# A change to a kernel

A Trainium2 kernel in raw Bass. Each change is traced through the code before it is run; then its result is given, and at the end why.

## The inputs

From the reference program:

~~~python
kernel_name = 'mk_early_fusion_d1_tok_img1024_r4_8daf4b'
~~~

The reference program's inputs, by name, type and shape:

~~~text
x: float32 [32, 3, 96, 96]
txt: float32 [32, 32, 256]
L0_tok_ln1_g: float32 [768]
L0_tok_ln1_b: float32 [768]
L0_tok_W_proj: float32 [768, 256]
L0_tok_b_proj: float32 [256]
L0_tok_ln2_g: float32 [256]
L0_tok_ln2_b: float32 [256]
L0_tok_cls_token: float32 [1, 1, 256]
L0_tok_pos_emb: float32 [1, 37, 256]
L0_attn_q_w: float32 [16, 64, 256]
L0_attn_q_b: float32 [16, 1, 64]
L0_attn_k_w: float32 [16, 64, 256]
L0_attn_k_b: float32 [16, 1, 64]
L0_attn_v_w: float32 [16, 64, 256]
L0_attn_v_b: float32 [16, 1, 64]
L0_attn_l_w: float32 [256, 1024]
L0_attn_l_b: float32 [1, 256]
L0_ffn_w_g: float32 [256, 8]
L0_ffn_c_fc: float32 [8, 256, 1024]
L0_ffn_c_proj: float32 [8, 1024, 256]
~~~

## The kernel

This version passes the check below. Parts that the changes do not touch are left out, as marked.

~~~python
from contextlib import ExitStack
import concourse.bass as bass
from concourse import mybir
F32 = mybir.dt.float32
F32R = mybir.dt.float32r
BF16 = mybir.dt.bfloat16
I32 = mybir.dt.int32
U32 = mybir.dt.uint32
ALU = mybir.AluOpType
ACT = mybir.ActivationFunctionType
AX = mybir.AxisListType.X
BATCH, SEQ, D = 32, 69, 256
NPATCH, NTXT, PD = 36, 32, 768
HEADS, HD = 16, 64
NEXP, FF, TOPK = 8, 1024, 2
TOKENS = BATCH * SEQ
CAP = TOPK * 5 * TOKENS // (4 * NEXP)
CAP += CAP % 2
EPS = 1e-5
SCALE = HD ** -0.5
KD = D // 128
# ... lines 22 to 29 stand in the diff
GROUPS = BATCH // BPG
GT = BPG * SEQ
TPG = 3
TR = GT // TPG
TILES = GROUPS * TPG
NQKV = 3 * PAIRS
UNITS = 2 * BPG
UH = HEADS // 2
UP = UH // 2
ROW = D + 1 + NEXP
NSLOT = NEXP * CAP
XR = CAP // 6
XT = CAP // XR
# ... lines 43 to 59 stand in the diff
    def of(self, f):
        if self.k is None:
            return f(self.i)
        return self.k * (f(self.i + self.span) - f(self.i)) + f(self.i)
def sweep(eng, body, n, head, tail, span):
    for i in range(head):
        body(Step(i))
    with eng.Fori(0, (n - head - tail) // span) as k:
        for i in range(head, head + span):
            body(Step(i, k, span))
    for i in range(n - tail, n):
        body(Step(i))
def wait(eng, sem, step, f):
    assert step.k is None or f(step.i) >= 0
    if step.k is not None or f(step.i) > 0:
        eng.wait_ge(sem, step.of(f))
def wait_apart(eng, sem, step, f):
    wait(eng, sem, step, f)
    if step.k is not None:
        eng.nop(nofuse=True)
def bank_uses():
    order = [("xt", 0, c) for c in range(KD)] + [("qkv", 0, c) for c in range(NQKV)]
    for g in range(GROUPS + 1):
# ... lines 83 to 85 left out
def qkv_of(u):
    first = (0, 0, 5, 8, 12, 15, 19, 22, NQKV)
    return range(first[u], first[u + 1])
def group_uses(g, u):
# ... lines 90 to 95 left out
    if g + 1 < GROUPS:
        if u == 0:
            uses += [("xt", g + 1, c) for c in range(KD)]
        uses += [("qkv", g + 1, c) for c in qkv_of(u)]
    return uses
# ... lines 101 to 107 stand in the diff
        def sb(name, shape, dt=F32, stack=ctx):
            return stack.enter_context(nc.sbuf_tensor(name, shape, dt))
        def sem(name):
            return ctx.enter_context(nc.semaphore(name))
        pair = [ctx.enter_context(nc.psum_tensor(f"pair{i}", [128, 2, 512], F32)) for i in range(2)]
        shared = [ctx.enter_context(nc.psum_tensor(f"shared{i}", [128, 512], F32)) for i in range(2)]
        vt_ps = ctx.enter_context(nc.psum_tensor("vt_ps", [128, 512], F32))
        ct_ps = ctx.enter_context(nc.psum_tensor("ct_ps", [128, 512], F32))
        ident = sb("ident", [128, 128])
        rows = sb("rows", [TR, TILES, ROW])
        xg = [sb(f"xg{i}", [XR, XT, ROW]) for i in range(2)]
        pos_sb = sb("pos_sb", [TR, TPG, D])
# ... lines 120 to 122 left out
        half = sb("half", [128, TPG])
# ... lines 124 to 127 left out
        bmem = ctx.enter_context(ExitStack())
        wq_hi = sb("wq_hi", [128, KD, NQKV * 128], F32R, bmem)
        wq_lo = sb("wq_lo", [128, KD, NQKV * 128], F32R, bmem)
        wl_hi = sb("wl_hi", [128, PAIRS, D], F32R, bmem)
        wl_lo = sb("wl_lo", [128, PAIRS, D], F32R, bmem)
        qkv = [sb(f"qkv{i}", [128, NQKV, GT], F32, bmem) for i in range(2)]
        ctx_hi = sb("ctx_hi", [128, PAIRS, GT], F32R, bmem)
        ctx_lo = sb("ctx_lo", [128, PAIRS, GT], F32R, bmem)
# ... lines 136 to 157 stand in the diff
        wl_raw = flat0[:, 0:PAIRS * D].rearrange("p (k n) -> p k n", k=PAIRS)
        at = PAIRS * D
        wp_raw = flat0[:, at:at + KP * D].rearrange("p (k n) -> p k n", k=KP)
        at += KP * D
        patch = [flat0[:, at + i * PD:at + (i + 1) * PD] for i in range(2)]
        at += 2 * PD
# ... lines 164 to 166 left out
        with ExitStack() as smem:
            xT_hi = sb("xT_hi", [128, KD, GT], F32R, smem)
            xT_lo = sb("xT_lo", [128, KD, GT], F32R, smem)
            expo = [sb(f"expo{i}", [SEQ, UH, SEQ], F32, smem) for i in range(2)]
            vals = [sb(f"vals{i}", [SEQ, UH, HD], F32, smem) for i in range(2)]
            top = sb("top", [SEQ, UH], F32, smem)
            zsum = sb("zsum", [SEQ, UH], F32, smem)
            zinv = sb("zinv", [SEQ, UH], F32, smem)
            yT = sb("yT", [128, KD, GT], F32, smem)
            x2T = sb("x2T", [128, KD, GT], F32, smem)
            xn = sb("xn", [TR, TPG, D], F32, smem)
            h2 = sb("h2", [TR, TPG, D], F32, smem)
            n_stat = sb("n_stat", [TR, TPG, 6], F32, smem)
            n_mv = sb("n_mv", [TR, TPG, 2], F32, smem)
            n_rs = sb("n_rs", [TR, TPG], F32, smem)
            m_stat = sb("m_stat", [TR, TPG, 6], F32, smem)
            m_mv = sb("m_mv", [TR, TPG, 2], F32, smem)
            m_rs = sb("m_rs", [TR, TPG], F32, smem)
        bmem.close()
        with ExitStack() as cmem:
# ... lines 187 to 190 left out
            first = sb("first", [TR, TOPK, TILES], F32, cmem)
# ... lines 192 to 214 left out
            yrow = [sb(f"yrow{i}", [XR, XT, D], F32, cmem) for i in range(2)]
        s_const, s_wp, s_small, s_wll = (sem(n) for n in ("s_const", "s_wp", "s_small", "s_wll"))
        s_wql = [sem(f"s_wql{i}") for i in range(2)]
        s_patch = [sem(f"s_patch{i}") for i in range(2)]
        s_pos, s_ident, s_wq_lo2, s_x2c = (sem(n) for n in ("s_pos", "s_ident", "s_wq_lo2", "s_x2c"))
        s_chosen = sem("s_chosen")
# ... lines 221 to 227 stand in the diff
        s_z_ln, s_zmul = sem("s_z_ln"), sem("s_zmul")
        s_wq_hi, s_wq_lo, s_wl_hi, s_wl_lo = (sem(n) for n in ("s_wq_hi", "s_wq_lo", "s_wl_hi", "s_wl_lo"))
        s_full = [sem(f"s_full{i}") for i in range(2)]
        s_free = [sem(f"s_free{i}") for i in range(2)]
        s_h, s_n_ln, s_xn, s_xT_hi, s_xT_lo, s_qkv = (sem(n) for n in ("s_h", "s_n_ln", "s_xn", "s_xT_hi", "s_xT_lo", "s_qkv"))
        s_vt, s_score, s_top, s_sub, s_exp, s_zs, s_zi, s_val, s_ctx, s_c_hi, s_c_lo = (
            sem(n) for n in ("s_vt", "s_score", "s_top", "s_sub", "s_exp", "s_zs", "s_zi", "s_val", "s_ctx", "s_c_hi", "s_c_lo"))
        s_yT, s_h2, s_m_ln, s_x2, s_x2T, s_logit, s_h2_out = (
            sem(n) for n in ("s_yT", "s_h2", "s_m_ln", "s_x2", "s_x2T", "s_logit", "s_h2_out"))
        s_pool, s_masks, s_route, s_gap, s_egap, s_rank_ps, s_fill, s_sent = (
            sem(n) for n in ("s_pool", "s_masks", "s_route", "s_gap", "s_egap", "s_rank_ps", "s_fill", "s_sent"))
        s_fcl, s_pjl, s_fc_hi, s_fc_lo, s_pj_hi, s_pj_lo = (
            sem(n) for n in ("s_fcl", "s_pjl", "s_fc_hi", "s_fc_lo", "s_pj_hi", "s_pj_lo"))
        s_xg = [sem(f"s_xg{i}") for i in range(2)]
        s_xe, s_xe_hi, s_xe_lo, s_mid, s_gelu, s_act_hi, s_act_lo, s_y, s_yrow, s_added = (
            sem(n) for n in ("s_xe", "s_xe_hi", "s_xe_lo", "s_mid", "s_gelu", "s_act_hi", "s_act_lo", "s_y", "s_yrow", "s_added"))
        def use(kind, step, shift, c):
            bank = USE[(kind, step.i + shift, c)][0]
            return bank, lambda i: USE[(kind, i + shift, c)][1]
        def f32(ap):
            return ap.bitcast(F32)
        def piece(st):
            c = st.of(lambda i: (i - 2) * PIECE)
            return slice(c, c + PIECE) if st.k is None else bass.ds(c, PIECE)
        block = ctx.enter_context(nc.Block())
        @block.sync
        def _(sp):
            sp.dma_start(wp_raw, w_proj.rearrange("(k p) n -> p k n", p=128)).then_inc(s_wp, 16)
            sp.dma_start(patch[0], patches[0]).then_inc(s_patch[0], 16)
# ... lines 257 to 259 left out
            sp.dma_start(g2_sb[:, :], ln2_g.broadcast_to([128, D])).then_inc(s_small, 16)
            sp.dma_start(b2_sb[:, :], ln2_b.broadcast_to([128, D])).then_inc(s_small, 16)
            sp.dma_start(zb_sb[:, :], b_proj.broadcast_to([128, D])).then_inc(s_small, 16)
            sp.dma_start(patch[1], patches[1]).then_inc(s_patch[1], 16)
# ... lines 264 to 310 stand in the diff
                sp.dma_start(out_tile[:, bass.ds(g * TPG, TPG), :], h2[:, :, :]).then_inc(s_h2_out, 16)
            def load_fc(e):
                sp.dma_start(raw_fc[:, :, :], c_fc[e].rearrange("o (k p) n -> p (o k) n", p=128)).then_inc(s_fcl, 16)
            def load_pj(e):
                sp.dma_start(raw_pj[:, :, :], c_proj[e].rearrange("o (k p) n -> p (o k) n", p=128)).then_inc(s_pjl, 16)
            def load_slots(e, p):
                sp.dma_start(xg[p][:, :, :],
                             slots_dram[bass.ds(e * CAP, CAP), :].rearrange("(t p) n -> p t n", p=XR))\
                  .then_inc(s_xg[p], 16)
            bank, n = USE[("logit", GROUPS - 1, 0)]
            sp.wait_ge(s_full[bank], n)
            sp.wait_ge(s_c_lo, UNITS * GROUPS)
            sp.wait_ge(s_free[0], USE[("logit", GROUPS - 1, 0)][1] - 1)
            load_fc(slice(0, 1))
            load_pj(slice(0, 1))
            sp.wait_ge(s_sent, 16 * TOPK * TILES)
            load_slots(0, 0)
            def stage_d(st):
                if st.i + 1 < NEXP:
                    nxt = st.of(lambda i: i + 1)
                    if st.i >= 1:
                        wait_apart(sp, s_added, st, lambda i: 16 * XT * i)
                    load_slots(nxt, (st.i + 1) % 2)
                    wait_apart(sp, s_fc_lo, st, lambda i: 4 * (i + 1))
                    load_fc(bass.ds(nxt, 1))
                    wait_apart(sp, s_pj_lo, st, lambda i: 4 * (i + 1))
                    load_pj(bass.ds(nxt, 1))
            sweep(sp, stage_d, NEXP, 1, 1, 2)
            sp.wait_ge(s_h2_out, 16 * GROUPS)
            sp.wait_ge(s_added, 16 * XT * NEXP)
        @block.gpsimd
        def _(pool):
            pool.memset(half[:, :], -0.5).then_inc(s_half, 1)
            pool.memset(pos_sb[:, :, :], 0.0).then_inc(s_pool, 1)
# ... lines 345 to 355 left out
                      allow_small_or_imprecise_dtypes=True).then_inc(s_masks, 1)
            pool.iota(base[:, :, :], pattern=[[CAP, NEXP], [0, TOPK * TILES]], base=FAR, channel_multiplier=0,
                      allow_small_or_imprecise_dtypes=True).then_inc(s_masks, 1)
# ... lines 359 to 364 stand in the diff
                if st.i >= 2:
                    p = st.i % 2
                    wait(pool, s_zn, st, lambda i: i - 1)
                    pool.tensor_tensor(z_row[p][:, :], z_row[p][:, :], g2_sb[:, :], ALU.mult).then_inc(s_zmul, 1)
                    wait(pool, s_zmul, st, lambda i: i - 1)
                    pool.tensor_tensor(z_row[p][:, :], z_row[p][:, :], b2_sb[:, :], ALU.add).then_inc(s_zrow, 1)
                if 1 <= st.i <= PT:
                    root(z_rs[:, :], st, s_z_ln, lambda i: 3 * i, s_z_rs)
                if st.i in PIECES:
                    w = piece(st)
# ... lines 375 to 390 stand in the diff
                    pool.wait_ge(s_pool, 3)
                pool.dma_start(slots_dram[bass.ds(e * CAP, CAP), :].rearrange("(t p) n -> p t n", p=XR),
                               xg[1][:, :, :]).then_inc(s_fill, 16)
            def root_in(st, shift):
                root(n_rs[:, :], st, s_n_ln, lambda i: 3 * (i + shift + 1), s_n_rs)
            def root_mid(st, shift):
                root(m_rs[:, :], st, s_m_ln, lambda i: 3 * (i + shift + 1), s_m_rs)
                g = st.of(lambda i: i + shift)
                wait_apart(pool, s_x2, st, lambda i: i + shift + 1)
                dst = rows[:, g * TPG:(g + 1) * TPG, 0:D] if st.k is None else rows[:, bass.ds(g * TPG, TPG), 0:D]
                pool.tensor_copy(dst, xn[:, :, :]).then_inc(s_x2c, 1)
            def stage_b(st):
                if st.i + 1 < GROUPS:
                    root_in(st, 1)
                if st.i + 2 < GROUPS:
                    add_positions(st, 2)
# ... lines 407 to 416 stand in the diff
            pool.wait_ge(s_masks, 8)
            pool.wait_ge(s_fill, 16 * NEXP)
            pool.wait_ge(s_x2c, GROUPS)
            pool.wait_ge(s_route, ROUTED)
            for n in range(TOPK * TILES):
                pool.indirect_dma_start(slots_dram, bass.IndirectOffsetOnAxis(ap=slot_ix[:, n:n + 1].bitcast(U32), axis=0),
                                        rows[:, n % TILES, :], None, bounds_check=NSLOT - 1, oob_is_err=False)\
                    .then_inc(s_sent, 16)
            def stage_d(st):
                p = st.i % 2
                wait(pool, s_added, st, lambda i: 16 * XT * i)
                if st.i == 0:
                    pool.wait_ge(s_h2_out, 16 * GROUPS)
                for t in range(XT):
                    wait_apart(pool, s_yrow, st, lambda i: XT * i + t + 1)
                    pool.indirect_dma_start(out, bass.IndirectOffsetOnAxis(ap=xg[p][:, t, D:D + 1].bitcast(U32), axis=0),
                                            yrow[p][:, t, :], None, bounds_check=TOKENS - 1, oob_is_err=False,
                                            compute_op=ALU.add).then_inc(s_added, 16)
            sweep(pool, stage_d, NEXP, 1, 1, 2)
        @block.scalar
        def _(act):
            act.wait_ge(s_wp_s, KP)
            act.activation(wp_hi, wp_g[:, :, :], ACT.Copy).then_inc(s_wp_hi, 1)
            def stage_a(st):
                if st.i < PT:
                    p = st.i % 2
                    wait(act, s_pT, st, lambda i: i + 1)
                    wait(act, s_z, st, lambda i: i - 1)
                    for h in range(2):
                        act.activation(pT_hi[p][:, 3 * h:3 * h + 3, :],
                                       pair[p][:, h, 0:384].rearrange("p (k n) -> p k n", k=3), ACT.Copy)\
                            .then_inc(s_pT_hi, 1)
                if st.i in PIECES:
# ... lines 450 to 460 stand in the diff
                act.activation(qkv[(st.i + shift) % 2][:, c, :], shared[bank][:, 0:GT], ACT.Identity,
                               bias=bq_sb[:, c:c + 1]).then_inc(s_free[bank], 1)
            def put_xT(st, shift):
                for c in range(KD):
                    bank, nth = use("xt", st, shift, c)
                    wait(act, s_full[bank], st, nth)
                    act.activation(xT_hi[:, c, :], shared[bank][:, 0:GT], ACT.Copy).then_inc(s_xT_hi, 1)
# ... lines 468 to 472 left out
            def put_ctx(st, u):
                wait(act, s_ctx, st, lambda i: UNITS * i + u + 1)
                act.activation(ctx_hi[:, UP * (u % 2):UP * (u % 2 + 1), SEQ * (u // 2):SEQ * (u // 2 + 1)],
                               ct_ps[:, 0:UP * SEQ].rearrange("p (k n) -> p k n", k=UP), ACT.Copy)\
# ... lines 477 to 483 left out
            def put_x2T(st, shift):
                for c in range(KD):
                    bank, nth = use("x2t", st, shift, c)
                    wait(act, s_full[bank], st, nth)
                    act.activation(x2T[:, c, :], shared[bank][:, 0:GT], ACT.Copy).then_inc(s_free[bank], 1)
            act.wait_ge(s_const, 48)
            act.wait_ge(s_wl_lo, 2)
            put_xT(Step(0), 0)
            for c in range(NQKV):
                put_qkv(Step(0), 0, c)
            put_exp(Step(-1), UNITS - 1)
            def stage_b(st):
                more, before = st.i + 1 < GROUPS, st.i >= 1
# ... lines 497 to 518 left out
            def split_fc(st, shift, q):
# ... lines 520 to 522 left out
                act.activation(fc_hi[:, :, w], raw_fc[:, :, w], ACT.Copy).then_inc(s_fc_hi, 1)
            def split_pj(st, q):
                wait(act, s_pjl, st, lambda i: 16 * (i + 1))
                wait(act, s_y, st, lambda i: XT * i)
                w = slice(q * KF // 4, (q + 1) * KF // 4)
                act.activation(pj_hi[:, w, :], raw_pj[:, w, :], ACT.Copy).then_inc(s_pj_hi, 1)
# ... lines 529 to 551 left out
            sweep(act, stage_d, NEXP, 1, 1, 2)
        @block.vector
        def _(dve):
# ... lines 555 to 558 left out
            dve.tensor_copy(b1_wide, b1_sb[:, :].unsqueeze(2).broadcast_to([128, KP, 128])).then_inc(s_b1w, 1)
            dve.wait_ge(s_wp_hi, 1)
            dve.tensor_tensor(wp_lo, wp_g[:, :, :], f32(wp_hi), ALU.subtract).then_inc(s_wp_lo, 1)
            def norm_patches(st, shift):
                p = (st.i + shift) % 2
                wait(dve, s_patch[p], st, lambda i: 16 * ((i + shift) // 2 + 1))
                x = patch[p]
                for h in range(2):
                    stats = dve.bn_stats(a_stat[:, h, :], x[:, h * 384:(h + 1) * 384])
                stats.then_inc(s_a_ln, 1)
                wait_apart(dve, s_a_ln, st, lambda i: 3 * (i + shift) + 1)
                dve.bn_aggr(a_mv[:, :], a_stat[:, :, :].rearrange("p a b -> p (a b)")).then_inc(s_a_ln, 1)
                wait(dve, s_a_ln, st, lambda i: 3 * (i + shift) + 2)
                dve.tensor_scalar(a_rs[:, :], a_mv[:, 1:2], EPS, None, ALU.add).then_inc(s_a_ln, 1)
            def norm_patches_end(st, shift):
                p = (st.i + shift) % 2
                x = patch[p]
                wait(dve, s_a_rs, st, lambda i: i + shift + 1)
                dve.tensor_scalar(x, x, a_mv[:, 0:1], a_rs[:, 0:1], ALU.subtract, ALU.mult).then_inc(s_pn, 1)
            def low_patches(st):
                p = st.i % 2
                for h in range(2):
                    wait(dve, s_pT_hi, st, lambda i: 2 * i + h + 1)
                    dve.tensor_tensor(pT_lo[p][:, 3 * h:3 * h + 3, :],
                                      pair[p][:, h, 0:384].rearrange("p (k n) -> p k n", k=3),
                                      f32(pT_hi[p][:, 3 * h:3 * h + 3, :]), ALU.subtract).then_inc(s_pT_lo, 1)
            def norm_z(st):
# ... lines 586 to 592 stand in the diff
                wait_apart(dve, s_z_ln, st, lambda i: 3 * (i - 1) + 1)
                dve.bn_aggr(z_mv[:, :], z_stat[:, :]).then_inc(s_z_ln, 1)
                wait(dve, s_z_ln, st, lambda i: 3 * (i - 1) + 2)
                dve.tensor_scalar(z_rs[:, :], z_mv[:, 1:2], EPS, None, ALU.add).then_inc(s_z_ln, 1)
            def norm_z_end(st):
# ... lines 598 to 603 stand in the diff
            dve.tensor_tensor(zb_sb[:, :], zb_sb[:, :], vt_ps[:, 0:D], ALU.add).then_inc(s_zb, 1)
            dve.wait_ge(s_zb, 1)
            def stage_a(st):
                if st.i + 1 < PT:
# ... lines 608 to 610 left out
                if st.i < PT:
                    low_patches(st)
                if st.i + 1 < PT:
                    norm_patches_end(st, 1)
                if 1 <= st.i <= PT:
                    norm_z(st)
                if st.i in PIECES:
                    w = piece(st)
# ... lines 619 to 651 stand in the diff
                done.then_inc(s_xn, 1)
            def low_xT(st, shift):
                for c in range(KD):
                    bank, nth = use("xt", st, shift, c)
                    wait(dve, s_xT_hi, st, lambda i: KD * (i + shift) + c + 1)
                    dve.tensor_tensor(xT_lo[:, c, :], shared[bank][:, 0:GT], f32(xT_hi[:, c, :]), ALU.subtract)\
                        .then_inc(s_xT_lo, 1)
                    dve.wait_ge(s_xT_lo, st.of(lambda i: KD * (i + shift) + c + 1))
                    dve.sem_inc(s_free[bank], 1)
            def take_max(st, u):
                sc = pair[u % 2][0:SEQ, :, 0:UP * SEQ].rearrange("s e (q k) -> s e q k", k=SEQ)
# ... lines 663 to 668 left out
                dve.tensor_tensor(ex, sc, tp.unsqueeze(3).broadcast_to([SEQ, 2, UP, SEQ]), ALU.subtract)\
                    .then_inc(s_sub, 1)
            def weigh_values(st, u):
                wait(dve, s_exp, st, lambda i: UNITS * i + u + 1)
                dve.tensor_reduce(zsum[:, :], expo[u % 2][:, :, :], AX, ALU.add).then_inc(s_zs, 1)
# ... lines 674 to 678 left out
                zi = zinv[:, :].rearrange("s (e q) -> s q e", e=2).unsqueeze(3).broadcast_to([SEQ, UP, 2, HD])
                dve.tensor_tensor(vals[u % 2][:, :, :].rearrange("s (q e) d -> s q e d", e=2),
                                  vt_ps[0:SEQ, :].rearrange("s (q e d) -> s q e d", e=2, d=HD), zi, ALU.mult)\
                    .then_inc(s_val, 1)
            def low_ctx(st, u):
                at = (slice(None), slice(UP * (u % 2), UP * (u % 2 + 1)), slice(SEQ * (u // 2), SEQ * (u // 2 + 1)))
                wait(dve, s_c_hi, st, lambda i: UNITS * i + u + 1)
                dve.tensor_tensor(ctx_lo[at], ct_ps[:, 0:UP * SEQ].rearrange("p (k n) -> p k n", k=UP),
# ... lines 687 to 693 stand in the diff
                    wait(dve, s_full[bank], st, nth)
                    src = rows[:, g * TPG + a:g * TPG + b, 0:D] if st.k is None else rows[:, bass.ds(g * TPG + a, b - a), 0:D]
                    dve.tensor_tensor(h2[:, a:b, :], shared[bank][0:TR, 0:(b - a) * D].rearrange("p (t d) -> p t d", d=D),
                                      src, ALU.add).then_inc(s_free[bank], 1)
            def norm_mid(st, shift):
# ... lines 699 to 702 left out
                for t in range(TPG):
                    stats = dve.bn_stats(m_stat[:, t, :], h2[:, t, :])
                stats.then_inc(s_m_ln, 1)
                wait_apart(dve, s_m_ln, st, lambda i: 3 * (i + shift) + 1)
                for t in range(TPG):
                    stats = dve.bn_aggr(m_mv[:, t, :], m_stat[:, t, :])
                stats.then_inc(s_m_ln, 1)
                wait(dve, s_m_ln, st, lambda i: 3 * (i + shift) + 2)
                dve.tensor_scalar(m_rs[:, :], m_mv[:, :, 1], EPS, None, ALU.add).then_inc(s_m_ln, 1)
            def norm_mid_end(st, shift):
                wait(dve, s_m_rs, st, lambda i: i + shift + 1)
                for t in range(TPG):
                    done = dve.tensor_scalar(xn[:, t, :], h2[:, t, :], m_mv[:, t, 0:1], m_rs[:, t:t + 1],
                                             ALU.subtract, ALU.mult)
                done.then_inc(s_x2, 1)
# ... lines 718 to 728 stand in the diff
            def stage_b(st):
                more, before = st.i + 1 < GROUPS, st.i >= 1
                for u in range(UNITS):
                    if u == 0 and more:
                        norm_in(st, 1)
# ... lines 734 to 740 left out
                    elif more:
                        take_max(Step(st.i + 1, st.k, st.span), 0)
# ... lines 743 to 751 left out
            sweep(dve, stage_b, GROUPS, 1, 1, 2)
            last = Step(GROUPS)
# ... lines 754 to 762 left out
            bank, n = USE[("logit", GROUPS - 1, 0)]
# ... lines 764 to 767 left out
            src = logits[:, :, :]
            for k in range(TOPK):
# ... lines 770 to 775 left out
                if k == 0:
                    link(dve.scalar_tensor_tensor(rest[:, :, :], picked, -3.0e38, src, ALU.mult, ALU.add))
                    src = rest[:, :, :]
# ... lines 779 to 786 left out
            count = vt_ps[0:TR, 0:NEXP * TOPK * TILES]
            total = ct_ps[0:TR, 0:NEXP * TOPK * TILES]
            link(dve.tensor_tensor_scan(upto[:, :], restart[:, :, :].rearrange("p e j -> p (e j)"), total, 0.0,
                                        ALU.mult, ALU.add))
            link(dve.tensor_tensor(upto[:, :], upto[:, :], total, ALU.subtract))
            link(dve.tensor_tensor(rank[:, :], upto[:, :], count, ALU.add))
            every = "p e k t -> p (e k t)"
            link(dve.tensor_scalar(kept[:, :, :, :].rearrange(every), rank[:, :], float(CAP), None, ALU.is_lt))
            sl = slot[:, :, :].rearrange("p e j -> p (e j)")
            link(dve.tensor_tensor(rank[:, :], rank[:, :], base[:, :, :].rearrange("p e j -> p (e j)"), ALU.add))
            link(dve.scalar_tensor_tensor(sl, kept[:, :, :, :].rearrange(every), -float(FAR), rank[:, :], ALU.mult, ALU.add))
            link(dve.tensor_tensor(sl, sl, chosen[:, :, :, :].rearrange(every), ALU.mult))
            link(dve.tensor_reduce(slot_f[:, :], slot[:, :, :].rearrange("p e j -> p j e"), AX, ALU.add))
            link(dve.tensor_copy(slot_ix[:, :], slot_f[:, :]))
            link(dve.tensor_tensor(kept[:, :, :, :], kept[:, :, :, :], chosen[:, :, :, :], ALU.mult))
            for k in range(TOPK):
                link(dve.tensor_tensor(wgt[:, :, k, :], kept[:, :, k, :],
                                       prob[:, k, :].unsqueeze(1).broadcast_to([TR, NEXP, TILES]), ALU.mult))
            link(dve.tensor_tensor(rows[:, :, D + 1:], wgt[:, :, 0, :].rearrange("p e t -> p t e"),
                                   wgt[:, :, 1, :].rearrange("p e t -> p t e"), ALU.add))
            assert links[0] == ROUTED
            def low_fc(st, shift, q):
                wait(dve, s_fc_hi, st, lambda i: 4 * (i + shift) + q + 1)
                w = slice(q * FF // 4, (q + 1) * FF // 4)
                dve.tensor_tensor(fc_lo[:, :, w], raw_fc[:, :, w], f32(fc_hi[:, :, w]), ALU.subtract).then_inc(s_fc_lo, 1)
            def low_pj(st, q):
                wait(dve, s_pj_hi, st, lambda i: 4 * i + q + 1)
                w = slice(q * KF // 4, (q + 1) * KF // 4)
                dve.tensor_tensor(pj_lo[:, w, :], raw_pj[:, w, :], f32(pj_hi[:, w, :]), ALU.subtract).then_inc(s_pj_lo, 1)
            def low_xe(st, shift):
                for n in range(2 * KD):
                    c, h = n // 2, n % 2
                    w = slice(h * 3 * XR, (h + 1) * 3 * XR)
                    wait(dve, s_xe_hi, st, lambda i: 2 * KD * (i + shift) + n + 1)
                    dve.tensor_tensor(xe_lo[:, c, w], (vt_ps, ct_ps)[h][:, 0:3 * XR], f32(xe_hi[:, c, w]), ALU.subtract)\
                        .then_inc(s_xe_lo, 1)
            for q in range(4):
                low_fc(Step(0), 0, q)
            low_xe(Step(0), 0)
            def stage_d(st):
                p = st.i % 2
# ... lines 828 to 835 stand in the diff
                    wait(dve, s_gelu, st, lambda i: KF * i + f + 1)
                    if f == 0:
                        wait(dve, s_y, st, lambda i: XT * i)
                    dve.tensor_copy(act_hi[:, f, :], act_f[f % 2][:, :]).then_inc(s_act_hi, 1)
                    wait(dve, s_act_hi, st, lambda i: KF * i + f + 1)
                    dve.tensor_tensor(act_lo[:, f, :], act_f[f % 2][:, :], f32(act_hi[:, f, :]), ALU.subtract)\
# ... lines 842 to 845 left out
                for t in range(XT // 2):
                    if more:
                        low_fc(st, 1, t)
                    put_y(t)
                if more:
                    low_fc(st, 1, 3)
# ... lines 852 to 857 stand in the diff
            def three(dst, terms, n_max=None):
                last = len(terms) - 1
                for n, (l_hi, l_lo, r_hi, r_lo) in enumerate(terms):
                    pe.matmul(dst, l_hi, r_hi, start=(n == 0), stop=False)
# ... lines 862 to 868 left out
            def turn_patches(st, shift):
# ... lines 870 to 872 left out
                for k in range(KP):
                    done = pe.transpose(pair[p][:, k // 3, k % 3 * 128:(k % 3 + 1) * 128],
                                        patch[p][:, k * 128:(k + 1) * 128], ident[:, :])
                done.then_inc(s_pT, 1)
# ... lines 877 to 883 left out
            turn_patches(Step(0), 0)
            pe.wait_ge(s_wp_lo, 1)
            def stage_a(st):
                if st.i + 1 < PT:
# ... lines 888 to 894 stand in the diff
                return bank
            def taken(st, kind, shift, blocks):
                for bank in range(2):
                    mine = [c for c in blocks if USE[(kind, st.i + shift, c)][0] == bank]
                    if mine:
                        wait(pe, s_free[bank], st, lambda i: USE[(kind, i + shift, mine[-1])][1])
            def ready(st, kind, nxt, shift):
                if use(kind, st, shift, KD - 1)[0] != use(nxt, st, shift, 0)[0]:
                    taken(st, kind, shift, [KD - 1])
            def turn_x(st, shift):
                wait(pe, s_xn, st, lambda i: i + shift + 1)
                for c in range(KD):
                    bank = free(st, "xt", shift, c)
                    for t in range(TPG):
# ... lines 909 to 911 left out
            def project_qkv(st, shift, c):
# ... lines 913 to 915 left out
                w = slice(c * 128, (c + 1) * 128)
                three(shared[bank][:, 0:GT], [(wq_hi[:, k, w], wq_lo[:, k, w], xT_hi[:, k, :], xT_lo[:, k, :])
                                              for k in range(KD)]).then_inc(s_full[bank], 1)
            def turn_values(st, u):
# ... lines 920 to 923 left out
                for q, c in enumerate(blocks):
                    done = pe.transpose(vt_ps[0:SEQ, q * 128:(q + 1) * 128],
                                        qkv[st.i % 2][:, c, b * SEQ:(b + 1) * SEQ], ident[:, :])
                done.then_inc(s_vt, 1)
            def score(st, u):
                b, h = u // 2, u % 2
                s = slice(b * SEQ, (b + 1) * SEQ)
# ... lines 931 to 979 left out
            pe.wait_ge(s_z1, PT)
# ... lines 981 to 988 left out
            pe.wait_ge(s_wl_lo, 2)
            score(Step(0), 0)
            def stage_b(st):
# ... lines 992 to 1037 left out
            turn_slots(Step(0), 0)
            def stage_d(st):
                wait(pe, s_xe_lo, st, lambda i: 2 * KD * (i + 1))
                wait(pe, s_fc_lo, st, lambda i: 4 * (i + 1))
                for f in range(KF):
                    wait(pe, s_gelu, st, lambda i: KF * i + f - 1)
                    w = slice(f * 128, (f + 1) * 128)
# ... lines 1045 to 1049 left out
                for t in range(XT):
                    if t == XT // 2 and st.i + 1 < NEXP:
# ... lines 1052 to 1054 left out
                    wait(pe, s_yrow, st, lambda i: XT * i + t - 1)
                    r = slice(t * XR, (t + 1) * XR)
# ... lines 1057 to 1059 left out
            sweep(pe, stage_d, NEXP, 1, 1, 2)
def kernel(x, txt, L0_tok_ln1_g, L0_tok_ln1_b, L0_tok_W_proj, L0_tok_b_proj, L0_tok_ln2_g, L0_tok_ln2_b,
           L0_tok_cls_token, L0_tok_pos_emb, L0_attn_q_w, L0_attn_q_b, L0_attn_k_w, L0_attn_k_b,
           L0_attn_v_w, L0_attn_v_b, L0_attn_l_w, L0_attn_l_b, L0_ffn_w_g, L0_ffn_c_fc, L0_ffn_c_proj):
    import numpy as np
    import concourse.bacc as bacc
    from concourse.bass_utils import run_bass_kernel_spmd
    def blocks(w):
# ... lines 1068 to 1074 stand in the diff
    b_qkv = np.concatenate([np.stack([q, k], 1).reshape(2 * PAIRS, 128), v.reshape(PAIRS, 128)]).T
    inputs = dict(
        patches=p, txt=txt, ln1_g=np.asarray(L0_tok_ln1_g).reshape(KP, 128).T,
        ln1_b=np.asarray(L0_tok_ln1_b).reshape(KP, 128).T, w_proj=L0_tok_W_proj,
        b_proj=np.asarray(L0_tok_b_proj).reshape(1, D), ln2_g=np.asarray(L0_tok_ln2_g).reshape(1, D),
        ln2_b=np.asarray(L0_tok_ln2_b).reshape(1, D), cls=np.asarray(L0_tok_cls_token).reshape(1, D),
        pos=np.asarray(L0_tok_pos_emb).reshape(NPATCH + 1, D), w_qkv=w_qkv, b_qkv=b_qkv,
        w_l=np.asarray(L0_attn_l_w).T, b_l=np.asarray(L0_attn_l_b).reshape(KD, 128).T, w_g=L0_ffn_w_g,
# ... lines 1083 to 1085 left out
    for name, a in inputs.items():
        arrays[name] = np.ascontiguousarray(a)
        args[name] = nc.dram_tensor(name, arrays[name].shape, mybir.dt.from_np(arrays[name].dtype), kind="ExternalInput").ap()
    out = nc.dram_tensor("out", (TOKENS, D), F32, kind="ExternalOutput").ap()
    program(nc, **args, out=out)
    r = run_bass_kernel_spmd(nc, [arrays], core_ids=[0])
    return r.results[0]["out"].reshape(BATCH, SEQ, D)
~~~

## The check

Each version is built for the chip and then run in the instruction-level simulator with its race detector on. The run must end, and the outputs must be finite and agree with the reference within bounds. A version can fail by a data race, a semaphore race, a deadlock, NaN or inf, wrong values, a read of memory that it has not written, or a refusal by the build. The simulator fills memory that was never written with NaN and refuses most reads of bytes that still belong to an earlier tile. The race detector takes semaphore waits and drains, with what follows from them, as order. Queue order serves between TensorE's matmuls and transposes, except in the row-tile case below; on another engine it does not order a compute instruction's write after an earlier compute instruction's read, whatever the distance. It also counts as data races, when nothing orders them, two engines on one PSUM bank and 32-partition quadrant, reads included; two matmuls from different row tiles of one tiling mode into one bank and quadrant; and two Pool instructions in which different Q7 cores both read or both write the same 16 partitions, the cores being counted from each operand's start partition. A wait on an engine's compute instruction covers its earlier compute instructions. Most reads of SBUF or PSUM bytes last written under another tensor's name are refused, padding included.

## Change 1, to the kernel above

~~~diff
--- before.py
+++ after.py
@@ -22,8 +22,7 @@
 KP = PD // 128
 KF = FF // 128
 PAIRS = HEADS // 2
-NR = 4
-PT = NPATCH // NR
+PT = BATCH * NPATCH // 128
 PIECES = range(2, 8)
 PIECE = 3 * HEADS * HD // len(PIECES)
 BPG = 4
@@ -43,17 +42,19 @@
 HALVES = ((0, CAP // 2 + CAP // 2 % 2), (CAP // 2 + CAP // 2 % 2, CAP))
 ROUTED = 28
 FAR = 1 << 20
-def pos_runs():
-    runs = []
+def runs(first, count):
+    found = []
     for b in range(BPG):
         n = 0
-        while n <= NPATCH:
-            t, r = divmod(b * SEQ + n, TR)
-            m = min(NPATCH + 1 - n, TR - r)
-            runs.append((n, r, t, m))
+        while n < count:
+            t, r = divmod(b * SEQ + first + n, TR)
+            m = min(count - n, TR - r)
+            found.append((b, n, r, t, m))
             n += m
-    return runs
-POS_RUNS = pos_runs()
+    return found
+POS_RUNS = runs(0, 1 + NPATCH)
+PATCH_RUNS = runs(1, NPATCH)
+TEXT_RUNS = runs(1 + NPATCH, NTXT)
 class Step:
     def __init__(self, i, k=None, span=1):
         self.i, self.k, self.span = i, k, span
@@ -101,7 +102,7 @@
 def program(nc, patches, txt, ln1_g, ln1_b, w_proj, b_proj, ln2_g, ln2_b, cls, pos,
             w_qkv, b_qkv, w_l, b_l, w_g, c_fc, c_proj, ident_in, out):
     USE = bank_uses()
-    h_dram = nc.dram_tensor("h_rows", (TOKENS, D), F32, kind="Internal").ap()
+    z_dram = nc.dram_tensor("patch_rows", (PT * 128, D), F32, kind="Internal").ap()
     slots_dram = nc.dram_tensor("slot_rows", (NSLOT, ROW), F32, kind="Internal").ap()
     ctx = ExitStack()
     with ctx:
@@ -136,22 +137,22 @@
         bq_sb = sb("bq_sb", [128, NQKV], F32, bmem)
         bl_sb = sb("bl_sb", [128, KD], F32, bmem)
         wg_sb = sb("wg_sb", [128, KD, NEXP], F32, bmem)
+        z_stat = sb("z_stat", [128, 6], F32, bmem)
+        z_mv = sb("z_mv", [128, 2], F32, bmem)
+        z_rs = sb("z_rs", [128, 1], F32, bmem)
+        z_row = [sb(f"z_row{i}", [128, D], F32, bmem) for i in range(2)]
+        g2_sb = sb("g2_sb", [128, D], F32, bmem)
+        b2_sb = sb("b2_sb", [128, D], F32, bmem)
+        zb_sb = sb("zb_sb", [128, D], F32, bmem)
         with ExitStack() as amem:
             pT_hi = [sb(f"pT_hi{i}", [128, KP, 128], F32R, amem) for i in range(2)]
             pT_lo = [sb(f"pT_lo{i}", [128, KP, 128], F32R, amem) for i in range(2)]
             a_stat = sb("a_stat", [128, 2, 6], F32, amem)
             a_mv = sb("a_mv", [128, 2], F32, amem)
             a_rs = sb("a_rs", [128, 1], F32, amem)
-            z_stat = sb("z_stat", [128, 6], F32, amem)
-            z_mv = sb("z_mv", [128, 2], F32, amem)
-            z_rs = sb("z_rs", [128, 1], F32, amem)
-            z_row = [sb(f"z_row{i}", [128, D], F32, amem) for i in range(2)]
             wp_g = sb("wp_g", [128, KP, D], F32, amem)
             g1_sb = sb("g1_sb", [128, KP], F32, amem)
             b1_sb = sb("b1_sb", [128, KP], F32, amem)
-            g2_sb = sb("g2_sb", [128, D], F32, amem)
-            b2_sb = sb("b2_sb", [128, D], F32, amem)
-            zb_sb = sb("zb_sb", [128, D], F32, amem)
         flat0 = qkv[0][:, :, :].rearrange("p c n -> p (c n)")
         flat1 = qkv[1][:, :, :].rearrange("p c n -> p (c n)")
         wq_raw = flat1[:, 0:KD * NQKV * 128].rearrange("p (k n) -> p k n", k=KD)
@@ -221,7 +222,7 @@
         s_a_rs, s_z_rs, s_n_rs, s_m_rs, s_half = (sem(n) for n in ("s_a_rs", "s_z_rs", "s_n_rs", "s_m_rs", "s_half"))
         s_rest_rows = sem("s_rest_rows")
         s_zdma = [sem(f"s_zdma{i}") for i in range(2)]
-        s_rows = [sem("s_rows0"), sem("s_rows_rest")]
+        s_rows = [sem(f"s_rows{i}") for i in range(2)]
         s_a_ln, s_pn, s_pT, s_pT_hi, s_pT_lo, s_z, s_z1, s_zn, s_zrow, s_wp_s, s_wp_hi, s_wp_lo, s_b1w, s_bw, s_zb = (
             sem(n) for n in ("s_a_ln", "s_pn", "s_pT", "s_pT_hi", "s_pT_lo", "s_z", "s_z1", "s_zn", "s_zrow",
                              "s_wp_s", "s_wp_hi", "s_wp_lo", "s_b1w", "s_bw", "s_zb"))
@@ -264,47 +265,43 @@
             sp.dma_start(bq_sb[:, :], b_qkv).then_inc(s_const, 16)
             sp.dma_start(bl_sb[:, :], b_l).then_inc(s_const, 16)
             sp.dma_start(wg_sb[:, :, :], w_g.rearrange("(k p) n -> p k n", p=128)).then_inc(s_const, 16)
-            h_seq = h_dram.rearrange("(b s) d -> b s d", s=SEQ)
-            sp.dma_start(h_seq[:, 0, :], cls.broadcast_to([BATCH, D])).then_inc(s_rest_rows, 16)
-            sp.dma_start(h_seq[:, 1 + NPATCH:, :], txt).then_inc(s_rest_rows, 16)
+            every = rows[:, :, 0:D].rearrange("p (g t) d -> p t g d", t=TPG)
+            txt_seq = txt.rearrange("(g b) s d -> b s g d", b=BPG)
+            for b in range(BPG):
+                t, r = divmod(b * SEQ, TR)
+                sp.dma_start(every[r:r + 1, t, :, :], cls.unsqueeze(1).broadcast_to([1, GROUPS, D])).then_inc(s_rest_rows, 16)
+            for b, n, r, t, m in TEXT_RUNS:
+                sp.dma_start(every[r:r + m, t, :, :], txt_seq[b, n:n + m, :, :]).then_inc(s_rest_rows, 16)
+            sp.dma_start(wl_raw, w_l.rearrange("(k p) n -> p k n", p=128)).then_inc(s_wll, 16)
             sp.wait_ge(s_pool, 1)
-            for n, r, t, m in POS_RUNS:
+            for _, n, r, t, m in POS_RUNS:
                 sp.dma_start(pos_sb[r:r + m, t, :], pos[n:n + m, :]).then_inc(s_pos, 16)
-            h_slot = h_dram.rearrange("(b s) d -> s b d", s=SEQ)
-            def store_rows(st):
-                j = st.of(lambda i: i - 2)
-                p = st.i % 2
-                wait_apart(sp, s_zrow, st, lambda i: i - 1)
-                for r in range(NR):
-                    sp.dma_start(h_slot[bass.ds(j * NR + (1 + r), 1), :, :],
-                                 z_row[p][r * BATCH:(r + 1) * BATCH, :]).then_inc(s_zdma[p], 16)
+            def load_rows(st, shift):
+                g = st.of(lambda i: i + shift)
+                for n in range(2):
+                    wait_apart(sp, s_zdma[(st.i + shift + n) % 2], st, lambda i: 16 * ((i + shift + n) // 2 + 1))
+                wait_apart(sp, s_rows[(st.i + shift) % 2], st, lambda i: 16 * len(PATCH_RUNS) * ((i + shift) // 2))
+                for b, n, r, t, m in PATCH_RUNS:
+                    sp.dma_start(rows[r:r + m, bass.ds(g * TPG + t, 1), 0:D],
+                                 z_dram[bass.ds((g * BPG + b) * NPATCH + n, m), :].rearrange("(m o) d -> m o d", o=1))\
+                      .then_inc(s_rows[(st.i + shift) % 2], 16)
             def stage_a(st):
                 if st.i in PIECES:
                     w = piece(st)
                     sp.dma_start(wq_raw[:, :, w], w_qkv.rearrange("(k p) n -> p k n", p=128)[:, :, w])\
                       .then_inc(s_wql[st.i % 2], 16)
-                if st.i == PT - 1:
-                    sp.dma_start(wl_raw, w_l.rearrange("(k p) n -> p k n", p=128)).then_inc(s_wll, 16)
-                if 1 <= st.i < PT:
-                    if st.i + 1 < PT:
-                        wait_apart(sp, s_pT, st, lambda i: i)
-                        j = st.of(lambda i: i + 1)
-                        sp.dma_start(patch[(st.i + 1) % 2],
-                                     patches[bass.ds(j, 1), :, :].rearrange("o p n -> (o p) n"))\
-                          .then_inc(s_patch[(st.i + 1) % 2], 16)
+                if st.i + 2 < PT:
+                    wait_apart(sp, s_pT, st, lambda i: i + 1)
+                    j = st.of(lambda i: i + 2)
+                    sp.dma_start(patch[st.i % 2], patches[bass.ds(j, 1), :, :].rearrange("o p n -> (o p) n"))\
+                      .then_inc(s_patch[st.i % 2], 16)
                 if st.i >= 2:
-                    store_rows(st)
-            sweep(sp, stage_a, PT + 2, 2, 3, 2)
-            for p in range(2):
-                sp.wait_ge(s_zdma[p], 16 * NR * ((PT + 1 - p) // 2))
-            sp.wait_ge(s_rest_rows, 32)
-            h_tile = h_dram.rearrange("(t p) d -> p t d", p=TR)
-            sp.dma_start(rows[:, 0:TPG, 0:D], h_tile[:, 0:TPG, :]).then_inc(s_rows[0], 16)
-            with sp.Fori(1, GROUPS) as g:
-                sp.dma_start(rows[:, bass.ds(g * TPG, TPG), 0:D],
-                             h_tile[:, bass.ds(g * TPG, TPG), :]).then_inc(s_rows[1], 16)
-                sp.wait_ge(s_rows[1], 16 * g)
-                sp.nop(nofuse=True)
+                    j = st.of(lambda i: i - 2)
+                    wait_apart(sp, s_zrow, st, lambda i: i - 1)
+                    sp.dma_start(z_dram[bass.ds(j * 128, 128), :], z_row[st.i % 2][:, :]).then_inc(s_zdma[st.i % 2], 16)
+                if st.i >= 3:
+                    load_rows(st, -3)
+            sweep(sp, stage_a, PT + 2, 3, 4, 2)
             out_tile = out.rearrange("(t p) d -> p t d", p=TR)
             with sp.Fori(0, GROUPS) as g:
                 sp.wait_ge(s_h2, g + 1)
@@ -359,6 +356,11 @@
             def root(rs, st, ready, f, done):
                 wait(pool, ready, st, f)
                 pool.tensor_tensor(rs, rs, half[0:rs.shape[0], 0:rs.shape[1]], ALU.pow).then_inc(done, 1)
+            def add_positions(st, shift):
+                g = st.of(lambda i: i + shift)
+                wait(pool, s_rows[(st.i + shift) % 2], st, lambda i: 16 * len(PATCH_RUNS) * ((i + shift) // 2 + 1))
+                r = rows[:, g * TPG:(g + 1) * TPG, 0:D] if st.k is None else rows[:, bass.ds(g * TPG, TPG), 0:D]
+                pool.tensor_tensor(r, r, pos_sb[:, :, :], ALU.add).then_inc(s_h, 1)
             def stage_a(st):
                 if st.i + 1 < PT:
                     root(a_rs[:, :], st, s_a_ln, lambda i: 3 * (i + 2), s_a_rs)
@@ -375,16 +377,14 @@
                     wait(pool, s_wq_hi, st, lambda i: i - 1)
                     pool.tensor_tensor(wq_lo[:, 0, w], wq_raw[:, 0, w], f32(wq_hi[:, 0, w]), ALU.subtract)\
                         .then_inc(s_wq_lo, 1)
+                if st.i == PT - 1:
+                    pool.wait_ge(s_pos, 16 * len(POS_RUNS))
+                    pool.wait_ge(s_rest_rows, 16 * (BPG + len(TEXT_RUNS)))
+                    add_positions(Step(0), 0)
             pool.wait_ge(s_half, 1)
             root(a_rs[:, :], Step(0), s_a_ln, lambda i: 3, s_a_rs)
             pool.wait_ge(s_small, 80)
-            sweep(pool, stage_a, PT + 2, 2, 3, 2)
-            pool.wait_ge(s_pos, 16 * len(POS_RUNS))
-            def add_positions(st, shift):
-                g = st.of(lambda i: i + shift)
-                wait(pool, s_rows[st.i + shift > 0], st, lambda i: 16 * max(i + shift, 1))
-                r = rows[:, g * TPG:(g + 1) * TPG, 0:D] if st.k is None else rows[:, bass.ds(g * TPG, TPG), 0:D]
-                pool.tensor_tensor(r, r, pos_sb[:, :, :], ALU.add).then_inc(s_h, 1)
+            sweep(pool, stage_a, PT + 2, 3, 4, 2)
             def fill_slots(st):
                 e = st.of(lambda i: i)
                 if st.i == 0:
@@ -407,10 +407,9 @@
                 if st.i >= 1:
                     root_mid(st, -1)
                 fill_slots(st)
-            add_positions(Step(0), 0)
             root_in(Step(0), 0)
             add_positions(Step(0), 1)
-            sweep(pool, stage_b, GROUPS, 1, 2, 1)
+            sweep(pool, stage_b, GROUPS, 1, 3, 2)
             root_mid(Step(GROUPS), -1)
             pool.iota(rows[:, :, D:D + 1].bitcast(I32), pattern=[[TR, TILES], [0, 1]], base=0, channel_multiplier=1)\
                 .then_inc(s_masks, 1)
@@ -450,11 +449,11 @@
                     w = piece(st)
                     wait(act, s_wql[st.i % 2], st, lambda i: 16 * (i // 2))
                     act.activation(wq_hi[:, :, w], wq_raw[:, :, w], ACT.Copy).then_inc(s_wq_hi, 1)
-            sweep(act, stage_a, PT + 2, 2, 3, 2)
-            act.wait_ge(s_wll, 16)
-            for c in range(2):
-                w = slice(c * 4, (c + 1) * 4)
-                act.activation(wl_hi[:, w, :], wl_raw[:, w, :], ACT.Copy).then_inc(s_wl_hi, 1)
+                if st.i in (PT - 1, PT):
+                    act.wait_ge(s_wll, 16)
+                    w = slice((st.i - PT + 1) * 4, (st.i - PT + 2) * 4)
+                    act.activation(wl_hi[:, w, :], wl_raw[:, w, :], ACT.Copy).then_inc(s_wl_hi, 1)
+            sweep(act, stage_a, PT + 2, 3, 4, 2)
             def put_qkv(st, shift, c):
                 bank, nth = use("qkv", st, shift, c)
                 wait(act, s_full[bank], st, nth)
@@ -586,7 +585,7 @@
                 p = (st.i - 1) % 2
                 z = z_row[p][:, :]
                 wait(dve, s_z, st, lambda i: i)
-                wait(dve, s_zdma[p], st, lambda i: 16 * NR * ((i - 1) // 2))
+                wait(dve, s_zdma[p], st, lambda i: 16 * ((i - 1) // 2))
                 dve.tensor_tensor(z, shared[p][:, 0:D], zb_sb[:, :], ALU.add).then_inc(s_z1, 1)
                 wait(dve, s_z1, st, lambda i: i)
                 dve.bn_stats(z_stat[:, :], z).then_inc(s_z_ln, 1)
@@ -598,6 +597,23 @@
                 z = z_row[st.i % 2][:, :]
                 wait(dve, s_z_rs, st, lambda i: i - 1)
                 dve.tensor_scalar(z, z, z_mv[:, 0:1], z_rs[:, 0:1], ALU.subtract, ALU.mult).then_inc(s_zn, 1)
+            def rows_of(st, shift):
+                g = st.of(lambda i: i + shift)
+                if st.k is None:
+                    return [rows[:, g * TPG + t, 0:D] for t in range(TPG)]
+                return [rows[:, bass.ds(g * TPG + t, 1), 0:D].rearrange("p o d -> p (o d)") for t in range(TPG)]
+            def norm_in(st, shift):
+                src = rows_of(st, shift)
+                wait(dve, s_h, st, lambda i: i + shift + 1)
+                for t in range(TPG):
+                    stats = dve.bn_stats(n_stat[:, t, :], src[t])
+                stats.then_inc(s_n_ln, 1)
+                wait_apart(dve, s_n_ln, st, lambda i: 3 * (i + shift) + 1)
+                for t in range(TPG):
+                    stats = dve.bn_aggr(n_mv[:, t, :], n_stat[:, t, :])
+                stats.then_inc(s_n_ln, 1)
+                wait(dve, s_n_ln, st, lambda i: 3 * (i + shift) + 2)
+                dve.tensor_scalar(n_rs[:, :], n_mv[:, :, 1], EPS, None, ALU.add).then_inc(s_n_ln, 1)
             norm_patches(Step(0), 0)
             norm_patches_end(Step(0), 0)
             dve.wait_ge(s_bw, 1)
@@ -619,33 +635,17 @@
                     wait(dve, s_wq_hi, st, lambda i: i - 1)
                     dve.tensor_tensor(wq_lo[:, 1, w], wq_raw[:, 1, w], f32(wq_hi[:, 1, w]), ALU.subtract)\
                         .then_inc(s_wq_lo2, 1)
-            sweep(dve, stage_a, PT + 2, 2, 3, 2)
-            for c in range(2):
-                dve.wait_ge(s_wl_hi, c + 1)
-                w = slice(c * 4, (c + 1) * 4)
-                dve.tensor_tensor(wl_lo[:, w, :], wl_raw[:, w, :], f32(wl_hi[:, w, :]), ALU.subtract)\
-                    .then_inc(s_wl_lo, 1)
-            def rows_of(st, shift):
-                g = st.of(lambda i: i + shift)
-                if st.k is None:
-                    return [rows[:, g * TPG + t, 0:D] for t in range(TPG)]
-                return [rows[:, bass.ds(g * TPG + t, 1), 0:D].rearrange("p o d -> p (o d)") for t in range(TPG)]
-            def norm_in(st, shift):
-                src = rows_of(st, shift)
-                wait(dve, s_h, st, lambda i: i + shift + 1)
-                for t in range(TPG):
-                    stats = dve.bn_stats(n_stat[:, t, :], src[t])
-                stats.then_inc(s_n_ln, 1)
-                wait_apart(dve, s_n_ln, st, lambda i: 3 * (i + shift) + 1)
-                for t in range(TPG):
-                    stats = dve.bn_aggr(n_mv[:, t, :], n_stat[:, t, :])
-                stats.then_inc(s_n_ln, 1)
-                wait(dve, s_n_ln, st, lambda i: 3 * (i + shift) + 2)
-                dve.tensor_scalar(n_rs[:, :], n_mv[:, :, 1], EPS, None, ALU.add).then_inc(s_n_ln, 1)
+                if st.i in (PT - 1, PT):
+                    dve.wait_ge(s_wl_hi, st.i - PT + 2)
+                    w = slice((st.i - PT + 1) * 4, (st.i - PT + 2) * 4)
+                    dve.tensor_tensor(wl_lo[:, w, :], wl_raw[:, w, :], f32(wl_hi[:, w, :]), ALU.subtract)\
+                        .then_inc(s_wl_lo, 1)
+                if st.i == PT:
+                    norm_in(Step(0), 0)
+            sweep(dve, stage_a, PT + 2, 3, 4, 2)
             def norm_in_end(st, shift):
                 src = rows_of(st, shift)
                 wait(dve, s_n_rs, st, lambda i: i + shift + 1)
-                wait(dve, s_x2c, st, lambda i: i + shift - 2)
                 for t in range(TPG):
                     done = dve.tensor_scalar(xn[:, t, :], src[t], n_mv[:, t, 0:1], n_rs[:, t:t + 1],
                                              ALU.subtract, ALU.mult)
@@ -687,7 +687,6 @@
                                   f32(ctx_hi[at]), ALU.subtract).then_inc(s_c_lo, 1)
             def residual(st, shift):
                 g = st.of(lambda i: i + shift)
-                wait(dve, s_h2_out, st, lambda i: 16 * (i + shift))
                 parts = ((0, 2), (2, TPG))
                 for n, (a, b) in enumerate(parts):
                     bank, nth = use("ytr", st, shift, n)
@@ -718,11 +717,12 @@
             def put_logits(st, shift):
                 g = st.of(lambda i: i + shift)
                 bank, nth = use("logit", st, shift, 0)
+                wait(dve, s_x2c, st, lambda i: i + shift + 1)
+                wait(dve, s_h2_out, st, lambda i: 16 * (i + shift + 1))
                 wait(dve, s_full[bank], st, nth)
                 dst = logits[:, g * TPG:(g + 1) * TPG, :] if st.k is None else logits[:, bass.ds(g * TPG, TPG), :]
                 dve.tensor_copy(dst, shared[bank][0:TR, 0:TPG * NEXP].rearrange("p (t e) -> p t e", e=NEXP))\
                     .then_inc(s_free[bank], 1)
-            norm_in(Step(0), 0)
             norm_in_end(Step(0), 0)
             low_xT(Step(0), 0)
             take_max(Step(0), 0)
@@ -828,8 +828,6 @@
                 col = D + 1 + st.of(lambda i: i)
                 def put_y(t):
                     wait(dve, s_y, st, lambda i: XT * i + t + 1)
-                    if t == 0:
-                        wait(dve, s_added, st, lambda i: 16 * XT * (i - 1))
                     w = xg[p][:, t, col:col + 1] if st.k is None else xg[p][:, t, bass.ds(col, 1)]
                     dve.tensor_scalar(yrow[p][:, t, :], shared[t % 2][0:XR, 0:D], w, None, ALU.mult).then_inc(s_yrow, 1)
                 for f in range(KF):
@@ -852,6 +850,9 @@
                     low_xe(st, 1)
                 for t in range(XT // 2, XT):
                     put_y(t)
+                wait(dve, s_added, st, lambda i: 16 * XT * i)
+                if st.k is not None:
+                    dve.nop(nofuse=True)
             sweep(dve, stage_d, NEXP, 1, 1, 2)
         @block.tensor
         def _(pe):
@@ -888,7 +889,7 @@
                     turn_patches(st, 1)
                 if st.i < PT:
                     project(st)
-            sweep(pe, stage_a, PT + 2, 2, 3, 2)
+            sweep(pe, stage_a, PT + 2, 3, 4, 2)
             def free(st, kind, shift, c):
                 bank, nth = use(kind, st, shift, c)
                 wait(pe, s_free[bank], st, lambda i: nth(i) - 1)
@@ -1068,7 +1069,7 @@
         return np.asarray(w).reshape(PAIRS, 128, -1)
     side = 96 // 16
     p = np.asarray(x).reshape(BATCH, 3, side, 16, side, 16).transpose(0, 2, 4, 3, 5, 1)
-    p = p.reshape(BATCH, PT, NR, PD).transpose(1, 2, 0, 3).reshape(PT, NR * BATCH, PD)
+    p = p.reshape(PT, 128, PD)
     q, k, v = blocks(L0_attn_q_w), blocks(L0_attn_k_w), blocks(L0_attn_v_w)
     w_qkv = np.concatenate([np.stack([q, k], 1).reshape(2 * PAIRS, 128, D), v]).transpose(2, 0, 1).reshape(D, NQKV * 128)
     q, k, v = blocks(L0_attn_q_b), blocks(L0_attn_k_b), blocks(L0_attn_v_b)
~~~

### Trace

1. Hunks in order.
- PT = 32·36//128 = 9 (same value); NR removed.
- `pos_runs` becomes `runs(first, count)`, giving POS_RUNS, PATCH_RUNS, TEXT_RUNS.
- `h_dram` [2208,256] becomes `z_dram` [1152,256].
- z_stat, z_mv, z_rs, z_row, g2_sb, b2_sb, zb_sb move from amem to bmem.
- s_rows has one semaphore per parity.
- SP: cls and text go straight into `rows`; wl_raw is loaded early; patches are prefetched one stage earlier; z is stored whole; `load_rows` added; sweep is 3,4,2.
- Pool: `add_positions` moves up, its group 0 runs at stage 8; stage_b sweep is 1,3,2.
- ACT and DVE: the wl split moves into stages 8 and 9; DVE `norm_in` of group 0 runs at stage 9.
- DVE: the s_x2c wait leaves `norm_in_end` and the s_h2_out wait leaves `residual`; both go to `put_logits`. The s_added wait goes from `put_y` to the stage end.
- Host: patches are reshaped to (9,128,768).

2. Runs, with TR=92, SEQ=69. PATCH_RUNS: b0 t0 r1 m36; b1 starts at row 70: t0 r70 m22, t1 r0 m14; b2 row 139: t1 r47 m36; b3 row 208: t2 r24 m36. That is 5 runs. TEXT_RUNS: t0 r37 m32; t1 r14 m32; t1 r83 m9 and t2 r0 m23; t2 r60 m32: 5 runs. cls sits at t0 r0, t0 r69, t1 r46, t2 r23. Tile 0 is 0 | 1–36 | 37–68 | 69 | 70–91, complete. Tile 1 is 0–13 | 14–45 | 46 | 47–82 | 83–91, complete. Tile 2 is 0–22 | 23 | 24–59 | 60–91, complete. No hole holding NaN remains.

3. Shapes. `every[r:r+m, t, :, :]` is [m,8,256] and `txt_seq[b, n:n+m, :, :]` is [m,8,256]; cls becomes [1,1,256] broadcast to [1,8,256]. The partition is dim 0 alone. s_rest_rows reaches 16·9=144 and pool waits `16 * (BPG + len(TEXT_RUNS))` = 144.

4. Content. Host rows are now b·36+n. Group g reads z_dram rows 144g to 144g+143; the last is (31·36)+35=1151, in bounds. Tiles needed: g=0 → 0,1; g=4 (576..719) → 4,5; g=7 (1008..1151) → 7,8. Always g and g+1.

5. Does a load outrun its store? At stage i=g+3, SP has issued tile i-2=g+1. The waits are s_zdma[(g+n)%2] ≥ 16·((g+n)//2+1). g=0: 16 and 16. g=3: s_zdma[1]≥32 (tile 3), s_zdma[0]≥48 (tile 4). g=7: s_zdma[1]≥64, s_zdma[0]≥80 (tile 8). Tile g+2 on the same semaphore is issued a stage later, after the wait. The Trainium skill's DMA page says a dependent DMA must wait for the full completion count; these do.

6. SP sweep: (11-3-4)//2=2 trips, covering 3,4 then 5,6; tail 7..10. Store runs at i=2..10 (tiles 0..8), load_rows at 3..10 (groups 0..7), pieces at 2..7. The patch load needs i+2<9: i=0..6, tiles 2..8. All formulas advance linearly over span 2.

7. Patch prefetch: at stage i the wait is s_pT≥i+1, so the transpose of tile i is done before `patch[st.i % 2]` is refilled. This equals the former condition shifted by one. DVE waits 16·((i+1)//2+1) on that parity: tile 2 → 32, the second load. The first wait was met before s_pT rose.

8. Could SP deadlock? At stage 3 it issues piece 3, waits s_pT≥4 (PE stage 2), loads patch 5, waits s_zrow≥2 (pool stage 3, needing DVE `norm_patches(4)`, whose patch was loaded at SP stage 2), then waits for its own stores. Piece 4 goes out first thing at stage 4. None of these depends on a later SP instruction.

9. s_rows: group g waits 80·(g//2) before issuing, so groups of one parity do not mix. Pool waits 80·(g//2+1): g=0:80, g=1:80, g=2:160, g=7:320. Pool stage_b trips: (8-1-3)//2=2, i=1..4, tail 5,6,7; adds are for g=i+2=2..7, with 0 and 1 done before. Parity needs span 2, and it is 2. All eight happen once; s_h reaches 8.

10. z_row reuse: DVE waits 16·((i-1)//2). Tile 2 (i=3) needs 16, tile 8 (i=9) 64: one DMA per tile now, consistent.

11. `norm_in(Step(0), 0)` during stage 9 writes n_stat, n_mv, n_rs in smem, which overlays amem while stage A still lives. smem offsets: xT 4416, expo 4416, vals 4096, top/zsum/zinv 96, yT and x2T 4416, xn and h2 6144; n_stat starts near 23584. amem: pT_hi and pT_lo 12288, small tiles about 60, wp_g 6144, g1 and b1 48, about 18.6 KB even padded. So n_stat lies above every amem tile. The moved z tiles are in bmem and clear too.

12. Order for it: pool stage 8 adds positions after s_pos≥80, s_rest_rows≥144, s_rows[0]≥80, and increments s_h; DVE stage 9 waits s_h≥1. Pool stage 9 needs s_zn≥8 and s_z_ln≥27, both issued by DVE ahead of norm_in, if the hidden norm_z_end call stands in its usual early place. Pool root_in after its sweep waits s_n_ln≥3. No cycle is visible.

13. wl: wl_raw fills qkv0 columns 0..2047, disjoint from wp_raw (2048..3583) and patches (3584..5119). ACT waits s_wll at static stages 8,9, slices 0..4 and 4..8; DVE waits s_wl_hi 1,2. s_wl_lo reaches 2, still gating ACT before qkv0 is overwritten.

14. Space. bmem: 49152+16384+52992+17664+168+5156 = 141516. Top: ident 512, rows 25440, xg 12720, pos 3072, half 12 = 41756. smem about 23584+216=23800. Sum 207072 against about 212800, leaving about 5700 before padding and hidden top-level tiles (lines 120–122, 124–127). The full total cannot be formed; a refusal is possible but not shown.

15. xn: the old wait protected norm_in_end(g=i+1) with s_x2c≥i-1. Now put_logits(g) waits s_x2c≥g+1, which pool produces after s_x2≥g+1, incremented earlier by norm_mid_end. If put_logits(g) runs in stage g+1, it precedes the next norm_in_end. The call lines are hidden, but "logit" of g is likely placed in that stage. s_h2_out≥16(g+1) there covers h2 before residual(g+1); SP stores h2 on s_h2, which is independent of logits in the printed lines.

16. yrow: the stage i end waits s_added≥96·i, so experts 0..i-1 are added before stage i+1 rewrites buffer (i+1)%2, last used by i-1. Of DVE's counts, Pool's adds for i-1 wait only for s_yrow, already given. Last: 96·7=672, reachable.

17. Nothing certain fails. The riskiest access is `load_rows` reading z_dram, closed by `wait_apart(sp, s_zdma[...])`. The remaining risks are SBUF space and the hidden position of put_logits. Forecast: the version should pass.

Verdict before the run: it passes the check (chance of passing: 80 in 100).

### Result

The version passed the check.

## Why change 1 passed

A near version failed with a semaphore race:

~~~text
SemaphoreRace: SP (I-93) increments semaphore 119:s_zdma from 16 to 32 and is not ordered after DVE (I-1940)'s wait for it >= 16, which can be met by SP (I-88) (incremented it to 16) and also by this update: on hardware the wait may pass after either.
~~~

From that version to this one:

~~~diff
--- before.py
+++ after.py
@@ -222,5 +222,5 @@
         s_a_rs, s_z_rs, s_n_rs, s_m_rs, s_half = (sem(n) for n in ("s_a_rs", "s_z_rs", "s_n_rs", "s_m_rs", "s_half"))
         s_rest_rows = sem("s_rest_rows")
-        s_zdma = sem("s_zdma")
+        s_zdma = [sem(f"s_zdma{i}") for i in range(2)]
         s_rows = [sem(f"s_rows{i}") for i in range(2)]
         s_a_ln, s_pn, s_pT, s_pT_hi, s_pT_lo, s_z, s_z1, s_zn, s_zrow, s_wp_s, s_wp_hi, s_wp_lo, s_b1w, s_bw, s_zb = (
@@ -279,5 +279,7 @@
             def load_rows(st, shift):
                 g = st.of(lambda i: i + shift)
-                wait_apart(sp, s_zdma, st, lambda i: 16 * (i + shift + 2))
+                for n in range(2):
+                    wait_apart(sp, s_zdma[(st.i + shift + n) % 2], st, lambda i: 16 * ((i + shift + n) // 2 + 1))
+                wait_apart(sp, s_rows[(st.i + shift) % 2], st, lambda i: 16 * len(PATCH_RUNS) * ((i + shift) // 2))
                 for b, n, r, t, m in PATCH_RUNS:
                     sp.dma_start(rows[r:r + m, bass.ds(g * TPG + t, 1), 0:D],
@@ -294,12 +296,11 @@
                     sp.dma_start(patch[st.i % 2], patches[bass.ds(j, 1), :, :].rearrange("o p n -> (o p) n"))\
                       .then_inc(s_patch[st.i % 2], 16)
-                if st.i >= 4:
-                    load_rows(st, -4)
                 if st.i >= 2:
                     j = st.of(lambda i: i - 2)
                     wait_apart(sp, s_zrow, st, lambda i: i - 1)
-                    sp.dma_start(z_dram[bass.ds(j * 128, 128), :], z_row[st.i % 2][:, :]).then_inc(s_zdma, 16)
-            sweep(sp, stage_a, PT + 2, 4, 4, 1)
-            load_rows(Step(PT + 2), -4)
+                    sp.dma_start(z_dram[bass.ds(j * 128, 128), :], z_row[st.i % 2][:, :]).then_inc(s_zdma[st.i % 2], 16)
+                if st.i >= 3:
+                    load_rows(st, -3)
+            sweep(sp, stage_a, PT + 2, 3, 4, 2)
             out_tile = out.rearrange("(t p) d -> p t d", p=TR)
             with sp.Fori(0, GROUPS) as g:
@@ -585,5 +586,5 @@
                 z = z_row[p][:, :]
                 wait(dve, s_z, st, lambda i: i)
-                wait(dve, s_zdma, st, lambda i: 16 * (i - 2))
+                wait(dve, s_zdma[p], st, lambda i: 16 * ((i - 1) // 2))
                 dve.tensor_tensor(z, shared[p][:, 0:D], zb_sb[:, :], ALU.add).then_inc(s_z1, 1)
                 wait(dve, s_z1, st, lambda i: i)
~~~

The place that could most easily break is the completion count of the z stores, `s_zdma`. DVE waits on it before it refills a `z_row` buffer.

In the near version every store incremented one `s_zdma`. At stage 3 DVE waited `16 * (i - 2)` = 16 for tile 0's store before writing tile 2 into `z_row[0]`. SP could issue tile 1's store at its stage 3, because `s_zrow` ≥ 2 does not depend on that DVE wait. The message names these parts: the store I-88 (to 16), the store I-93 (to 32) and the wait of DVE I-1940. The rule comes from the message, and the Trainium skill's DMA page states the hazard: two DMAs in flight on one semaphore can fill a count with increments from both.

Here the store uses `.then_inc(s_zdma[st.i % 2], 16)` and DVE waits `16 * ((i - 1) // 2)` on `s_zdma[p]`. The next increment of `s_zdma[0]` is tile 2's store. It needs `s_zrow` ≥ 3, which follows DVE's write of tile 2 and so its wait for 16. In `load_rows` SP also waits for tiles g and g+1 before it issues g+2. The kernel before the change split `s_zdma` by parity too.

The added `s_rows` wait likely serves the same end for the row loads; that fault alone was not run.

On a chip. No chip run of this version is shown, and a pass in the simulator leaves that open.

The trace in hindsight. The forecast was right. Step 5 decided most: the waits for tiles g and g+1 on separate parities, with "Tile g+2 on the same semaphore is issued a stage later". Step 9 applied the same test to `s_rows`. Step 10 recounted DVE's values (16 for tile 2, 64 for tile 8) correctly but did not show that no other store can feed that wait; either `s_zrow` ≥ 3 before tile 2's store or the waits of step 5 supply that link. Steps 12, 14 and 15 rested on left-out lines: the `norm_z_end` call, hidden tiles, and the `put_logits` call. The pass settles for the build and the simulator that space suffices and that these placements hold.

To carry over. When DMA stores through alternating buffers signal a consumer, check that each wait's count can be filled only by DMAs it is meant to cover, and that the next DMA on that semaphore is issued only after that wait or after the earlier one's full count.
